# A change to a kernel

A Trainium2 kernel in Tile for eight cores. Each change is traced through the code before it is run; then its result is given, and at the end why.

## The inputs

From the reference program:

~~~python
kernel_name = 'mk_sandwich_d1_jaxref_r4_aecb24'
~~~

The reference program's inputs, by name, type and shape, before any split over the cores:

~~~text
L0_attn_hidden: bfloat16 [2, 2048, 256]
L0_attn_norm1_w: bfloat16 [256]
L0_attn_norm2_w: bfloat16 [256]
L0_attn_g_wq: bfloat16 [256, 256]
L0_attn_g_kv_down: bfloat16 [256, 64]
L0_attn_g_k_up: bfloat16 [64, 64]
L0_attn_g_v_up: bfloat16 [64, 64]
L0_attn_g_wo: bfloat16 [256, 256]
L0_attn_l_wq: bfloat16 [256, 256]
L0_attn_l_wk: bfloat16 [256, 64]
L0_attn_l_wv: bfloat16 [256, 64]
L0_attn_l_wo: bfloat16 [256, 256]
L0_ffn_w_gate: bfloat16 [704, 256]
L0_ffn_w_up: bfloat16 [704, 256]
L0_ffn_w_down: bfloat16 [256, 704]
~~~

## The kernel

This version passes the check below.

~~~python
import ml_dtypes
import numpy as np
import concourse.bass as bass
from concourse import mybir
F32 = mybir.dt.float32
BF = mybir.dt.bfloat16
HF = mybir.dt.float16
I32 = mybir.dt.int32
ACT = mybir.ActivationFunctionType
ALU = mybir.AluOpType
AX = mybir.AxisListType
ALL = ("core_a", "core_b", "hbm")
GRP = ("core_b", "hbm")
GROUPS = [list(range(8))]
NEG = -1e30
def input_shard_spec():
    return {
        "L0_attn_g_wq": (None, GRP),
        "L0_attn_g_k_up": (None, GRP),
        "L0_attn_g_v_up": (None, GRP),
        "L0_ffn_w_gate": (ALL, None),
        "L0_ffn_w_up": (ALL, None),
        "L0_ffn_w_down": (ALL, None),
    }
def _rope(pos, base):
    inv = 1.0 / base ** (np.arange(0, 16, 2, dtype=np.float32) / 16)
    f = pos.astype(np.float32)[:, None] * inv[None, :].astype(np.float32)
    return np.repeat(np.cos(f), 2, axis=1), np.repeat(np.sin(f), 2, axis=1)
def _consts():
    p = np.arange(128)
    ident = np.eye(128, dtype=np.float32)
    diag = np.where(p[None, :] >= p[:, None], 0.0, NEG).astype(np.float32)
    t = np.arange(64)
    kpos = p
    d = (64 + t)[None, :] - kpos[:, None]
    loc = np.where((d >= 0) & (d < 64), 0.0, NEG)
    first = loc.copy()
    first[:64] = NEG
    locm = np.concatenate([first] + [loc] * 7, 0).astype(np.float32)
    cb = np.concatenate([ident, diag, loc], 1).astype(ml_dtypes.bfloat16)
    cg, sg = _rope(np.arange(2048), 1000000.0)
    cg = cg.reshape(16, 128, 16).transpose(1, 0, 2).reshape(128, 256)
    sg = sg.reshape(16, 128, 16).transpose(1, 0, 2).reshape(128, 256)
    qpos = np.concatenate([64 + t, 64 + t])
    parts = [cg, sg]
    for ps in (qpos, kpos):
        c, s = _rope(ps, 10000.0)
        parts += [c, s]
    cf = np.concatenate(parts, 1).astype(np.float32)
    return cb, cf, locm.astype(ml_dtypes.bfloat16)
def bc(ap, axis, n):
    a = ap.unsqueeze(axis)
    s = list(a.shape)
    s[axis] = n
    return a.to_broadcast(s)
def kernel(tc, ins, outs):
    nc = tc.nc
    V, S, G, T = nc.vector, nc.scalar, nc.gpsimd, nc.tensor
    hid = ins["L0_attn_hidden"]
    out = outs[0]
    pid = nc.sync.partition_id()
    batch = pid // 4
    cbn, cfn, lmn = _consts()
    d_cb = nc.inline_tensor(cbn, name="c_bf")
    d_cf = nc.inline_tensor(cfn, name="c_f32")
    d_lm = nc.inline_tensor(lmn, name="c_lm")
    from contextlib import ExitStack
    es = ExitStack()
    with es:
        cp = es.enter_context(tc.sbuf_pool(name="const", bufs=1))
        wk = es.enter_context(tc.sbuf_pool(name="work", bufs=2))
        pp = es.enter_context(tc.sbuf_pool(name="probs", bufs=4))
        ps_s = es.enter_context(tc.psum_pool(name="ps_s", bufs=2))
        ps_o = es.enter_context(tc.psum_pool(name="ps_o", bufs=1))
        ps_m = es.enter_context(tc.psum_pool(name="ps_m", bufs=2))
        ps_z = es.enter_context(tc.psum_pool(name="ps_z", bufs=1))
        S.preload_act_table_set("natural_log_exp_and_others")
        def misc(dt=F32, cols=512):
            return ps_m.tile([128, cols], dt, name="m", tag="m")
        xg = [cp.tile([128, 4, 256], BF, name=f"xg{c}") for c in range(4)]
        for c in range(4):
            nc.sync.dma_start(
                out=xg[c][:],
                in_=hid[bass.ds(batch, 1), c * 512:(c + 1) * 512, :].rearrange("o (t p) d -> p (o t) d", p=128),
            )
        cb = cp.tile([128, 320], BF, name="cb")
        S.dma_start(out=cb[:], in_=d_cb[:, :])
        identh = cp.tile([128, 128], HF, name="identh")
        V.tensor_copy(identh[:], cb[:, 0:128])
        ident, diag, locm = cb[:, 0:128], cb[:, 128:256], cb[:, 256:320]
        w_in = cp.tile([128, 2, 128], BF, name="w_in")
        S.dma_start(out=w_in[:, :, 0:64], in_=ins["L0_attn_g_wq"][:, :].rearrange("(k p) n -> p k n", p=128))
        S.dma_start(out=w_in[:, :, 64:128], in_=ins["L0_attn_g_kv_down"][:, :].rearrange("(k p) n -> p k n", p=128))
        kvu = cp.tile([64, 32], BF, name="kvu")
        nc.sync.dma_start(out=kvu[:, 0:16], in_=ins["L0_attn_g_k_up"][:, :])
        nc.sync.dma_start(out=kvu[:, 16:32], in_=ins["L0_attn_g_v_up"][:, :])
        nw = cp.tile([128, 4], BF, name="nw")
        G.dma_start(out=nw[:, 0:2], in_=ins["L0_attn_norm1_w"][:].rearrange("(k p) -> p k", p=128))
        G.dma_start(out=nw[:, 2:4], in_=ins["L0_attn_norm2_w"][:].rearrange("(k p) -> p k", p=128))
        cf = cp.tile([128, 576], F32, name="cf")
        G.dma_start(out=cf[:], in_=d_cf[:, :])
        Cg = cf[:, 0:256].rearrange("p (t d) -> p t d", d=16)
        Sg = cf[:, 256:512].rearrange("p (t d) -> p t d", d=16)
        tabs = [cf[:, 512 + 16 * i:528 + 16 * i] for i in range(4)]
        lw_in = cp.tile([128, 2, 384], BF, name="lw_in")
        for nm, a, b in (("l_wq", 0, 256), ("l_wk", 256, 320), ("l_wv", 320, 384)):
            G.dma_start(out=lw_in[:, :, a:b], in_=ins["L0_attn_" + nm][:, :].rearrange("(k p) n -> p k n", p=128))
        gwo = cp.tile([64, 4, 256], BF, name="gwo")
        G.dma_start(out=gwo[:], in_=ins["L0_attn_g_wo"][:, :].rearrange("(g p) n -> p g n", p=64))
        lwo = cp.tile([128, 2, 256], BF, name="lwo")
        lwo_d = ins["L0_attn_l_wo"][:, :].rearrange("(gi i d) n -> gi d i n", i=2, d=16)
        for gi in range(8):
            nc.sync.dma_start(out=lwo[gi * 16:(gi + 1) * 16], in_=lwo_d[gi])
        wf = cp.tile([128, 2, 256], BF, name="wf")
        nc.sync.dma_start(out=wf[0:88, 0, :], in_=ins["L0_ffn_w_gate"][:, :])
        nc.sync.dma_start(out=wf[0:88, 1, :], in_=ins["L0_ffn_w_up"][:, :])
        wd = cp.tile([128, 176], BF, name="wd")
        nc.sync.dma_start(out=wd[:], in_=ins["L0_ffn_w_down"][:, :].flatten().rearrange("(p f) -> p f", f=176))
        lm0 = cp.tile([128, 64], BF, name="lm0")
        nc.sync.dma_start(out=lm0[:], in_=d_lm[bass.ds(pid * 128, 128), :])
        xm = cp.tile([128, 2, 4, 256], BF, name="xm")
        first = nc.s_assert_within((pid - (pid + 7) // 8) * 64, 0, 384)
        def rows(b, start, n, nch):
            return bass.AP(hid[b].tensor, start * 256 + b * 2048 * 256, [[256, n], [512 * 256, nch], [1, 256]])
        for b in range(2):
            bs = slice(b * 64, b * 64 + 64)
            nc.sync.dma_start(out=xm[bs, 1], in_=rows(b, pid * 64, 64, 4))
            nc.sync.dma_start(out=xm[bs, 0, 0:1, :], in_=rows(b, first, 64, 1))
            nc.sync.dma_start(out=xm[bs, 0, 1:4, :], in_=rows(b, pid * 64 + 448, 64, 3))
        KT = cp.tile([128, 4, 2048], HF, name="KT")
        G.memset(KT[:].rearrange("p a b -> p (a b)").bitcast(F32), 0.0)
        QT = cp.tile([128, 2048], HF, name="QT")
        VA = cp.tile([128, 16, 17], BF, name="VA")
        G.memset(VA[:], 1.0)
        qtok = [cp.tile([128, 4, 128], HF, name=f"qtok{c}") for c in range(4)]
        ktok = [cp.tile([128, 4, 128], HF, name=f"ktok{i}") for i in range(2)]
        for q in qtok + ktok:
            V.memset(q[:].rearrange("p a b -> p (a b)").bitcast(F32), 0.0)
        for q in ktok:
            V.memset(q[:].rearrange("p t (h d) -> p t h d", d=32)[:, :, :, 16:17], 1.0)
        OT = cp.tile([64, 2112], BF, name="OT")
        G.memset(OT[:, 0:64], 0.0)
        qlt = cp.tile([128, 4, 128], HF, name="qlt")
        klt = cp.tile([128, 2, 128], HF, name="klt")
        for q in (qlt, klt):
            V.memset(q[:].rearrange("p a b -> p (a b)").bitcast(F32), 0.0)
        V.memset(klt[:].rearrange("p b (g d) -> p b g d", d=32)[:, :, :, 16:17], 1.0)
        VL = cp.tile([128, 2, 4, 17], BF, name="VL")
        G.memset(VL[:], 1.0)
        nwf = cp.tile([128, 4], F32, name="nwf")
        V.tensor_copy(nwf[:], nw[:])
        W1 = cp.tile([128, 2, 176], HF, name="W1")
        pk = misc(BF, 1024)
        for k in range(2):
            T.transpose(pk[0:64, k * 128:(k + 1) * 128], w_in[:, k, 64:128], ident)
        kvT = cp.tile([64, 256], BF, name="kvT")
        V.tensor_copy(kvT[:], pk[0:64, 0:256])
        pw = misc()
        for k in range(2):
            T.matmul(pw[:, k * 32:(k + 1) * 32], lhsT=kvT[:, k * 128:(k + 1) * 128], rhs=kvu[:], start=True, stop=True)
        for k in range(2):
            V.tensor_copy(W1[:, k, 0:64], w_in[:, k, 0:64])
            V.tensor_copy(W1[:, k, 64:80], pw[:, k * 32:k * 32 + 16])
            V.tensor_copy(W1[:, k, 160:176], pw[:, k * 32 + 16:k * 32 + 32])
        def swap(dst, src):
            d = dst.rearrange("p k (n two) -> p k n two", two=2)
            s = src.rearrange("p k (n two) -> p k n two", two=2)
            V.tensor_scalar(d[:, :, :, 0], s[:, :, :, 1], -1.0, None, ALU.mult)
            V.tensor_copy(d[:, :, :, 1], s[:, :, :, 0])
        swap(W1[:, :, 80:160], W1[:, :, 0:80])
        def rsqrt(dst, src, scale, bias):
            S.activation(dst, src, ACT.Ln, bias=bias, scale=scale)
            S.activation(dst, dst, ACT.Exp, scale=-0.5)
        cbias = {}
        def biasc(v):
            if v not in cbias:
                b = cp.tile([128, 1], F32, name=f"bias{len(cbias)}")
                V.memset(b[:], v)
                cbias[v] = b
            return cbias[v][:]
        def pre(c):
            st = wk.tile([128, 4, 6], F32, name="st", tag="st")
            mv = wk.tile([128, 4, 2], F32, name="mv", tag="mv")
            for t in range(4):
                V.bn_stats(st[:, t, :], xg[c][:, t, :])
                V.bn_aggr(mv[:, t, :], st[:, t, :])
            s1 = wk.tile([128, 4], F32, name="s1", tag="s1")
            rsqrt(s1[:], mv[:, :, 1], 1.0 + 1e-6, biasc(1e-11))
            a = wk.tile([128, 4, 256], HF, name="a", tag="a")
            aT = wk.tile([128, 2, 4, 128], HF, name="aT", tag="aT")
            pt = misc(HF, 1024)
            for t in range(4):
                V.tensor_scalar(a[:, t, :], xg[c][:, t, :], mv[:, t, 0:1], s1[:, t:t + 1], ALU.subtract, ALU.mult)
                for k in range(2):
                    i = k * 4 + t
                    T.transpose(pt[:, i * 128:(i + 1) * 128], a[:, t, k * 128:(k + 1) * 128], identh[:])
            S.activation(aT[:, 0].rearrange("p a b -> p (a b)"), pt[:, 0:512], ACT.Copy, scale=nwf[:, 0:1])
            V.tensor_scalar(aT[:, 1].rearrange("p a b -> p (a b)"), pt[:, 512:1024], nwf[:, 1:2], None, ALU.mult)
            ss = wk.tile([128, 4, 5], F32, name="ss", tag="ss")
            rot = wk.tile([128, 4, 80], F32, name="rot", tag="rot")
            for hf in range(2):
                pq = misc()
                pqv = pq[:].rearrange("p (t n) -> p t n", n=256)
                for tt in range(2):
                    t = hf * 2 + tt
                    for k in range(2):
                        T.matmul(pqv[:, tt, 0:176], lhsT=aT[:, k, t, :], rhs=W1[:, k, :], start=(k == 0), stop=(k == 1))
                sq = wk.tile([128, 2, 80], F32, name="sq", tag="sq")
                S.activation(sq[:], pqv[:, :, 0:80], ACT.Square)
                S.copy(VA[:, c * 4 + hf * 2:c * 4 + hf * 2 + 2, 0:16], pqv[:, :, 160:176])
                V.tensor_reduce(ss[:, hf * 2:hf * 2 + 2, :], sq[:].rearrange("p t (h d) -> p t h d", d=16), AX.X, ALU.add)
                tsl = slice(c * 4 + hf * 2, c * 4 + hf * 2 + 2)
                t1 = wk.tile([128, 2, 80], F32, name="t1", tag="t1")
                t2 = wk.tile([128, 2, 80], F32, name="t2", tag="t2")
                v4 = lambda x: x.rearrange("p t (h d) -> p t h d", d=16)
                V.tensor_tensor(v4(t1[:]), v4(pqv[:, :, 0:80]), bc(Cg[:, tsl, :], 2, 5), ALU.mult)
                V.tensor_tensor(v4(t2[:]), v4(pqv[:, :, 80:160]), bc(Sg[:, tsl, :], 2, 5), ALU.mult)
                V.tensor_tensor(rot[:, hf * 2:hf * 2 + 2, :], t1[:], t2[:], ALU.add)
            r = wk.tile([128, 4, 5], F32, name="r", tag="r")
            rsqrt(r[:], ss[:], 1.0 / 16, biasc(1e-6))
            q4 = qtok[c][:].rearrange("p t (h d) -> p t h d", d=32)
            k4 = ktok[c % 2][:].rearrange("p t (h d) -> p t h d", d=32)
            r4 = rot[:].rearrange("p t (h d) -> p t h d", d=16)
            for t in range(4):
                V.tensor_tensor(q4[:, t, :, 0:16], r4[:, t, 0:4, :], bc(r[:, t, 0:4], 2, 16), ALU.mult)
            kh = wk.tile([128, 4, 16], HF, name="kh", tag="kh")
            V.tensor_tensor(kh[:], r4[:, :, 4, :], bc(r[:, :, 4], 2, 16), ALU.mult)
            for t in range(4):
                G.tensor_copy(k4[:, t, :, 0:16], bc(kh[:, t, :], 1, 4))
            pq = misc(HF, 1024)
            for t in range(4):
                T.transpose(pq[:, t * 128:(t + 1) * 128], qtok[c][:, t, :], identh[:])
                T.transpose(pq[:, 512 + t * 128:512 + (t + 1) * 128], ktok[c % 2][:, t, :], identh[:])
            V.tensor_copy(QT[:, c * 512:(c + 1) * 512], pq[:, 0:512])
            for h in range(4):
                hs = slice(h * 32, h * 32 + 32)
                if h % 2:
                    V.tensor_copy(KT[hs, h, c * 512:(c + 1) * 512], pq[hs, 512:1024])
                else:
                    S.copy(KT[hs, h, c * 512:(c + 1) * 512], pq[hs, 512:1024])
        def attend(c):
            segs = []
            for kt in range(4 * c):
                for h in range(4):
                    segs.append([(kt, h, 0)])
            b0 = 4 * c
            for h in range(4):
                segs.append([(b0, h, 0)])
            for h in range(4):
                segs.append([(b0 + 1, h, 128), (b0 + 3, h, 384)])
            for h in (0, 2):
                segs.append([(b0 + 2, h, 256), (b0 + 2, h + 1, 256)])
            oacc = ps_o.tile([128, 16, 32], F32, name="oacc", tag="oacc")
            for u in range(0, len(segs), 2):
                sc = ps_s.tile([128, 1024], F32, name="sc", tag="sc")
                pr = pp.tile([128, 1024], HF, name="pr", tag="pr")
                todo = []
                for s2 in range(2):
                    col = s2 * 512
                    for kt, h, q0 in segs[u + s2]:
                        w = 512 - q0
                        dg = kt >= b0
                        T.matmul(sc[:, col:col + w], lhsT=KT[:, h, kt * 128:(kt + 1) * 128],
                                 rhs=QT[:, c * 512 + q0:(c + 1) * 512], start=True, stop=not dg, skip_group_check=True)
                        if dg:
                            T.matmul(sc[:, col:col + 128], lhsT=ident, rhs=diag, start=False, stop=True, skip_group_check=True)
                        for j in range(q0 // 128, 4):
                            todo.append((col + j * 128 - q0, kt, h, j))
                        col += w
                S.activation(pr[:], sc[:], ACT.Exp, scale=0.25)
                for n, (col, kt, h, j) in enumerate(todo):
                    T.matmul(oacc[:, j * 4 + h, 0:17], lhsT=pr[:, col:col + 128], rhs=VA[:, kt, :],
                             start=(u == 0 and n == 0), stop=(kt == b0 + j), skip_group_check=True)
            rl = wk.tile([128, 16], F32, name="rl", tag="rl")
            V.reciprocal(rl[:], oacc[:, :, 16])
            on = wk.tile([128, 16, 16], BF, name="on", tag="on")
            V.tensor_tensor(on[:], oacc[:, :, 0:16], bc(rl[:], 2, 16), ALU.mult)
            po = misc(BF, 1024)
            for j in range(4):
                T.transpose(po[0:64, j * 128:(j + 1) * 128], on[:, j * 4:(j + 1) * 4, :].rearrange("p a b -> p (a b)"), ident)
            V.tensor_copy(OT[:, 64 + c * 512:64 + (c + 1) * 512], po[0:64, 0:512])
        rx = [cp.tile([64, 8, 128], BF, name=f"rx{c}") for c in range(4)]
        def exchange(c):
            base = OT[:, c * 512:c * 512 + 128]
            src = bass.AP(base.tensor, base.offset, [list(base.ap[0]), [64, 8], [1, 128]])
            with tc.collective(replica_groups=GROUPS, shared_outs=[rx[c][:]], sems=1) as cc:
                inc = cc.remote_dma_broadcast_einops(rx[c][:], src, remote_sem=cc.sems[0], rearrange="R p S n -> S p R n")
                cc.wait_inc(cc.sems[0], inc, acquire=[rx[c][:]])
        def quant(dst, src, p, nb, tag):
            n = nb * 16
            am = wk.tile([128, 44], F32, name="am", tag="am")[:, 0:nb]
            iv = wk.tile([128, 44], F32, name="iv", tag="iv")[:, 0:nb]
            v = wk.tile([128, 44, 16], F32, name="qv", tag="qv")[:, 0:nb]
            m = wk.tile([128, 704], F32, name="qm", tag="qm")[:, 0:n]
            vf = v[:].rearrange("p b d -> p (b d)")
            V.tensor_reduce(am[0:p], src, AX.X, ALU.max, apply_absolute_value=True)
            V.tensor_scalar(am[0:p], am[0:p], (1.0 + 2.0 ** -22) / 6.0, 1e-12, ALU.mult, ALU.max)
            V.reciprocal(iv[0:p], am[0:p])
            V.tensor_tensor(v[0:p], src, bc(iv[0:p], 2, 16), ALU.mult)
            V.tensor_scalar(m[0:p].bitcast(I32), vf[0:p].bitcast(I32), 0x7F800000, None, ALU.bitwise_and)
            V.tensor_scalar(m[0:p], m[0:p], 1.0, 1.5 * 2.0 ** 22, ALU.max, ALU.mult)
            V.tensor_tensor(vf[0:p], vf[0:p], m[0:p], ALU.add)
            V.tensor_tensor(vf[0:p], vf[0:p], m[0:p], ALU.subtract)
            V.tensor_tensor(dst, v[0:p], bc(am[0:p], 2, 16), ALU.mult)
        WQ = cp.tile([128, 8, 608], HF, name="WQ")
        def ffn_weights():
            wfq = cp.tile([128, 2, 256], HF, name="wfq")
            wdq = cp.tile([128, 176], HF, name="wdq")
            b16 = lambda x: x.rearrange("p (b d) -> p b d", d=16)
            quant(b16(wfq[0:88].rearrange("p a b -> p (a b)")), b16(wf[0:88].rearrange("p a b -> p (a b)")), 88, 32, "w")
            quant(b16(wdq[:]), b16(wd[:]), 128, 11, "d")
            mine = cp.tile([128, 608], HF, name="wmine")
            G.memset(mine[:, 352:608], 0.0)
            pt = misc(HF, 1024)
            for m in range(2):
                for k in range(2):
                    i = m * 2 + k
                    T.transpose(pt[:, i * 88:(i + 1) * 88], wfq[0:88, m, k * 128:(k + 1) * 128], identh[0:88, 0:88])
            V.tensor_copy(mine[:, 0:352], pt[:, 0:352])
            pt = misc(HF, 1024)
            for u in range(2):
                T.transpose(pt[0:88, u * 128:(u + 1) * 128], wdq[:, u * 88:(u + 1) * 88], identh[:])
            for u in range(2):
                V.tensor_copy(mine[0:88, 352 + u * 128:480 + u * 128].rearrange("p (q n) -> p q n", q=4),
                              pt[0:88, u * 128:(u + 1) * 128].rearrange("p (n q) -> p q n", q=4))
            with tc.collective(replica_groups=GROUPS, shared_outs=[WQ[:]], sems=1) as cc:
                inc = cc.remote_dma_broadcast_einops(WQ[:], mine[:], remote_sem=cc.sems[0], repeat="R p n -> S p R n")
                cc.wait_inc(cc.sems[0], inc, acquire=[WQ[:]])
        WL = cp.tile([128, 2, 704], BF, name="WL")
        def local_weights():
            G.tensor_copy(WL[:, :, 0:256], lw_in[:, :, 0:256])
            G.tensor_copy(WL[:, :, 512:576], lw_in[:, :, 256:320])
            G.tensor_copy(WL[:, :, 640:704], lw_in[:, :, 320:384])
            swap(WL[:, :, 256:512], WL[:, :, 0:256])
            swap(WL[:, :, 576:640], WL[:, :, 512:576])
        res_all = [cp.tile([128, 8, 256], BF, name=f"res{c}") for c in range(4)]
        def ln_stats(src, n):
            st = wk.tile([128, n, 6], F32, name="lst", tag=f"lst{n}")
            mv = wk.tile([128, n, 2], F32, name="lmv", tag=f"lmv{n}")
            rs = wk.tile([128, n], F32, name="lrs", tag=f"lrs{n}")
            for t in range(n):
                V.bn_stats(st[:, t, :], src[t])
                V.bn_aggr(mv[:, t, :], st[:, t, :])
            rsqrt(rs[:], mv[:, :, 1], 1.0, biasc(1e-5))
            return mv, rs
        def post(c):
            xs = [xm[:, 0, c, :], xm[:, 1, c, :]]
            mv, rs = ln_stats(xs, 2)
            x1 = wk.tile([128, 2, 256], F32, name="x1", tag="x1")
            for t in range(2):
                V.tensor_scalar(x1[:, t, :], xs[t], mv[:, t, 0:1], rs[:, t:t + 1], ALU.subtract, ALU.mult)
            pz = ps_z.tile([128, 512], F32, name="pz", tag="pz")
            for t in range(2):
                for b in range(2):
                    for g in range(4):
                        T.matmul(pz[b * 64:b * 64 + 64, t * 256:(t + 1) * 256], lhsT=rx[c][:, b * 4 + g, t * 64:(t + 1) * 64],
                                 rhs=gwo[:, g, :], start=(g == 0), stop=(g == 3 and t == 0), skip_group_check=True)
            y = wk.tile([128, 2, 256], F32, name="y", tag="y")
            V.tensor_tensor(y[:].rearrange("p a b -> p (a b)"), pz[:], x1[:].rearrange("p a b -> p (a b)"), ALU.add)
            ssy = wk.tile([128, 2], F32, name="ssy", tag="ssy")
            junk = wk.tile([128, 256], BF, name="junk", tag="junk")
            for h in range(2):
                S.activation(junk[:], y[:, h, :], ACT.Square, accum_out=ssy[:, h:h + 1])
            s2 = wk.tile([128, 2], F32, name="s2", tag="s2")
            rsqrt(s2[:], ssy[:], 1.0 / 256, biasc(1e-6))
            a2 = wk.tile([128, 2, 256], HF, name="a2", tag="a2")
            for h in range(2):
                V.tensor_scalar(a2[:, h, :], y[:, h, :], s2[:, h:h + 1], None, ALU.mult)
            pt = misc(HF, 1024)
            a2T = wk.tile([128, 2, 2, 2, 64], HF, name="a2T", tag="a2T")
            for k in range(2):
                for t in range(2):
                    o = (k * 2 + t) * 128
                    T.transpose(pt[:, o:o + 128], a2[:, t, k * 128:(k + 1) * 128], identh[:])
            p5 = pt[:, 0:512].rearrange("p (k t b n) -> p k b t n", k=2, t=2, b=2)
            for k in range(2):
                V.tensor_scalar(a2T[:, k], p5[:, k], nwf[:, 2 + k:3 + k], None, ALU.mult)
            pq = misc()
            for b in range(2):
                for k in range(2):
                    T.matmul(pq[b * 64:b * 64 + 64, :], lhsT=a2T[:, k, b, 1, :], rhs=WL[:, k, 0:512], start=(k == 0), stop=(k == 1))
            pk = misc()
            for b in range(2):
                for k in range(2):
                    T.matmul(pk[:, b * 192:(b + 1) * 192], lhsT=a2T[:, k, b].rearrange("p t n -> p (t n)"), rhs=WL[:, k, 512:704],
                             start=(k == 0), stop=(k == 1))
            pkv = pk[:, 0:384].rearrange("p (b n) -> p b n", b=2)
            sq = wk.tile([128, 24, 16], F32, name="lsq", tag="lsq")
            S.activation(sq[:, 0:16, :].rearrange("p a b -> p (a b)"), pq[:, 0:256], ACT.Square)
            S.activation(sq[:, 16:24, :].rearrange("p (b g) d -> p b (g d)", b=2), pkv[:, :, 0:64], ACT.Square)
            V.tensor_copy(VL[:, :, :, 0:16], pkv[:, :, 128:192].rearrange("p b (g d) -> p b g d", d=16))
            ssl = wk.tile([128, 24], F32, name="ssl", tag="ssl")
            V.tensor_reduce(ssl[:], sq[:], AX.X, ALU.add)
            rl = wk.tile([128, 24], F32, name="lr", tag="lr")
            rsqrt(rl[:], ssl[:], 1.0 / 16, biasc(1e-6))
            t1 = wk.tile([128, 24, 16], F32, name="lt1", tag="lt1")
            t2 = wk.tile([128, 24, 16], F32, name="lt2", tag="lt2")
            h16 = lambda x: x.rearrange("p (h d) -> p h d", d=16)
            V.tensor_tensor(t1[:, 0:16, :], h16(pq[:, 0:256]), bc(tabs[0], 1, 16), ALU.mult)
            V.tensor_tensor(t2[:, 0:16, :], h16(pq[:, 256:512]), bc(tabs[1], 1, 16), ALU.mult)
            bg = lambda x: x.rearrange("p (b g) d -> p b g d", b=2)
            kd = lambda x: x.rearrange("p b (g d) -> p b g d", d=16)
            b4 = lambda x: bc(bc(x, 1, 4), 1, 2)
            V.tensor_tensor(bg(t1[:, 16:24, :]), kd(pkv[:, :, 0:64]), b4(tabs[2]), ALU.mult)
            V.tensor_tensor(bg(t2[:, 16:24, :]), kd(pkv[:, :, 64:128]), b4(tabs[3]), ALU.mult)
            V.tensor_tensor(t1[:], t1[:], t2[:], ALU.add)
            for i in range(4):
                V.tensor_tensor(qlt[:, i, :].rearrange("p (g d) -> p g d", d=32)[:, :, 0:16],
                                t1[:, 0:16, :].rearrange("p (g i) d -> p g i d", i=4)[:, :, i, :],
                                bc(rl[:, 0:16].rearrange("p (g i) -> p g i", i=4)[:, :, i], 2, 16), ALU.mult)
            V.tensor_tensor(klt[:].rearrange("p b (g d) -> p (b g) d", d=32)[:, :, 0:16], t1[:, 16:24, :], bc(rl[:, 16:24], 2, 16), ALU.mult)
            pt = misc(HF, 1024)
            for i in range(4):
                T.transpose(pt[:, i * 128:(i + 1) * 128], qlt[:, i, :], identh[:])
            for b in range(2):
                T.transpose(pt[:, 512 + b * 128:640 + b * 128], klt[:, b, :], identh[:])
            qkT = wk.tile([128, 6, 128], HF, name="qkT", tag="qkT")
            V.tensor_copy(qkT[:].rearrange("p a b -> p (a b)"), pt[:, 0:768])
            mask = lm0[:] if c == 0 else locm
            pl = wk.tile([128, 4, 512], HF, name="pl", tag="pl")
            for g in range(4):
                gs = slice(g * 32, g * 32 + 32)
                sc = misc()
                T.matmul(sc[:].rearrange("p (a q) -> p a q", q=64), lhsT=ident, rhs=bc(mask, 1, 8), start=True, stop=False, skip_group_check=True)
                for b in range(2):
                    T.matmul(sc[:, b * 256:(b + 1) * 256], lhsT=qkT[gs, 4 + b, :], rhs=qkT[gs, 0:4, b * 64:(b + 1) * 64],
                             start=False, stop=True, skip_group_check=True)
                S.activation(pl[:, g, :], sc[:], ACT.Exp, scale=0.25)
            ol = misc()
            olv = ol[:].rearrange("p (a n) -> p a n", n=32)
            for b in range(2):
                for g in range(4):
                    for i1 in range(2):
                        T.matmul(olv[:, b * 8 + g * 2 + i1, 0:17], lhsT=pl[:, g, b * 256 + i1 * 128:b * 256 + (i1 + 1) * 128],
                                 rhs=VL[:, b, g, :], start=True, stop=True, skip_group_check=True)
            rr = wk.tile([128, 16], F32, name="lrr", tag="lrr")
            V.reciprocal(rr[:], olv[:, :, 16])
            on = wk.tile([128, 2, 128], BF, name="lon", tag="lon")
            V.tensor_tensor(on[:].rearrange("p b (a d) -> p (b a) d", d=16), olv[:, :, 0:16], bc(rr[:], 2, 16), ALU.mult)
            pt = misc(BF, 1024)
            for b in range(2):
                T.transpose(pt[:, b * 128:(b + 1) * 128], on[:, b, :], ident)
            oT = wk.tile([128, 2, 2, 64], BF, name="loT", tag="loT")
            V.tensor_copy(oT[:], pt[:, 0:256].rearrange("p (b i q) -> p i b q", b=2, i=2))
            for i2 in range(2):
                T.matmul(pz[:, 256:512], lhsT=oT[:, i2].rearrange("p b q -> p (b q)"), rhs=lwo[:, i2, :], start=False, stop=(i2 == 1), skip_group_check=True)
            z = wk.tile([128, 256], F32, name="z", tag="z")
            V.tensor_tensor(z[:], pz[:, 256:512], x1[:, 1, :], ALU.add)
            mv, rs = ln_stats([z[:]], 1)
            V.tensor_scalar(z[:], z[:], mv[:, 0, 0:1], rs[:, 0:1], ALU.subtract, ALU.mult)
            x2 = wk.tile([128, 256], F32, name="x2", tag="x2")
            V.tensor_tensor(x2[:], z[:], xm[:, 1, c, :], ALU.add)
            mv, rs = ln_stats([x2[:]], 1)
            x3 = wk.tile([128, 256], F32, name="x3", tag="x3")
            V.tensor_scalar(x3[:], x2[:], mv[:, 0, 0:1], rs[:, 0:1], ALU.subtract, ALU.mult)
            xq = wk.tile([128, 256], HF, name="xq", tag="xq")
            quant(h16(xq[:]), h16(x3[:]), 128, 16, "x")
            pt = misc(HF, 1024)
            for k in range(2):
                T.transpose(pt[:, k * 128:(k + 1) * 128], xq[:, k * 128:(k + 1) * 128], identh[:])
            xqT = wk.tile([128, 2, 128], HF, name="xqT", tag="xqT")
            V.tensor_copy(xqT[:].rearrange("p a b -> p (a b)"), pt[:, 0:256])
            hh = wk.tile([128, 704], F32, name="hh", tag="hh")
            for n2 in range(2):
                pg, pu = misc(), misc()
                for m, dst in ((0, pg), (1, pu)):
                    for k in range(2):
                        T.matmul(dst[:, 0:352].rearrange("p (r n) -> p r n", r=4), lhsT=xqT[:, k, :],
                                 rhs=WQ[:, n2 * 4:(n2 + 1) * 4, (m * 2 + k) * 88:(m * 2 + k + 1) * 88], start=(k == 0), stop=(k == 1))
                e = wk.tile([128, 352], F32, name="e", tag="e")
                S.activation(e[:], pg[:, 0:352], ACT.Exp, scale=-1.0)
                V.tensor_scalar(e[:], e[:], 2.0 ** 63, None, ALU.min)
                S.activation(e[:], e[:], ACT.Ln, bias=1.0)
                S.activation(e[:], e[:], ACT.Exp, scale=-1.0)
                V.scalar_tensor_tensor(e[:], pg[:, 0:352], -40.0, e[:], ALU.max, ALU.mult)
                V.tensor_tensor(hh[:, n2 * 352:(n2 + 1) * 352], e[:], pu[:, 0:352], ALU.mult)
            hq = wk.tile([128, 704], BF, name="hq", tag="hq")
            quant(h16(hq[:]), h16(hh[:]), 128, 44, "h")
            pt = misc(BF, 1024)
            for i in range(8):
                T.transpose(pt[0:88, i * 128:(i + 1) * 128], hq[:, i * 88:(i + 1) * 88], ident)
            hT = wk.tile([88, 8, 128], BF, name="hT", tag="hT")
            V.tensor_copy(hT[:].rearrange("p a b -> p (a b)"), pt[0:88, :])
            pf = misc()
            for i in range(8):
                q, u = i // 2, i % 2
                T.matmul(pf[:, 0:256].rearrange("p (r n) -> p r n", r=8), lhsT=hT[:, i, :],
                         rhs=WQ[0:88, :, 352 + u * 128 + q * 32:352 + u * 128 + (q + 1) * 32], start=(i == 0), stop=(i == 7))
            f = wk.tile([128, 256], F32, name="f", tag="f")
            V.tensor_copy(f[:], pf[:, 0:256])
            mv, rs = ln_stats([f[:]], 1)
            V.tensor_scalar(f[:], f[:], mv[:, 0, 0:1], rs[:, 0:1], ALU.subtract, ALU.mult)
            res = wk.tile([128, 256], BF, name="res", tag="res")
            V.tensor_tensor(res[:], f[:], x2[:], ALU.add)
            with tc.collective(replica_groups=GROUPS, shared_outs=[res_all[c][:]], sems=1) as cc:
                inc = cc.remote_dma_broadcast_einops(res_all[c][:], res[:], remote_sem=cc.sems[0], repeat="R p n -> S p R n")
                cc.wait_inc(cc.sems[0], inc, acquire=[res_all[c][:]])
            for b in range(2):
                nc.sync.dma_start(out=out[b, c * 512:(c + 1) * 512, :].rearrange("(s t) d -> t s d", t=64),
                                  in_=res_all[c][b * 64:(b + 1) * 64])
        for c in range(4):
            pre(c)
        local_weights()
        ffn_weights()
        attend(0)
        exchange(0)
        for c in range(1, 4):
            post(c - 1)
            attend(c)
            exchange(c)
        post(3)
~~~

## The check

Each version is built for the chip and then run in the instruction-level simulator with its race detector on. The run must end, and the outputs must be finite and agree with the reference within bounds. A version can fail by a data race, a semaphore race, a deadlock, NaN or inf, wrong values, a read of memory that it has not written, or a refusal by the build. The simulator fills memory that was never written with NaN and refuses most reads of bytes that still belong to an earlier tile. Tile gives a tile its slot at its first write; tiles of one tag take their slots in the order in which the code first writes them, while other ready work may be reordered; a deadlock over slots is found when the kernel is built.

## Change 1, to the kernel above

~~~diff
--- before.py
+++ after.py
@@ -490,22 +490,25 @@
             V.tensor_copy(f[:], pf[:, 0:256])
             mv, rs = ln_stats([f[:]], 1)
             V.tensor_scalar(f[:], f[:], mv[:, 0, 0:1], rs[:, 0:1], ALU.subtract, ALU.mult)
-            res = wk.tile([128, 256], BF, name="res", tag="res")
+            res = cp.tile([128, 256], BF, name=f"myres{c}")
             V.tensor_tensor(res[:], f[:], x2[:], ALU.add)
+            return res
+        def gather(c, res):
             with tc.collective(replica_groups=GROUPS, shared_outs=[res_all[c][:]], sems=1) as cc:
                 inc = cc.remote_dma_broadcast_einops(res_all[c][:], res[:], remote_sem=cc.sems[0], repeat="R p n -> S p R n")
                 cc.wait_inc(cc.sems[0], inc, acquire=[res_all[c][:]])
             for b in range(2):
                 nc.sync.dma_start(out=out[b, c * 512:(c + 1) * 512, :].rearrange("(s t) d -> t s d", t=64),
                                   in_=res_all[c][b * 64:(b + 1) * 64])
-        for c in range(4):
+        for c in (3, 0, 1, 2):
             pre(c)
         local_weights()
         ffn_weights()
-        attend(0)
-        exchange(0)
-        for c in range(1, 4):
-            post(c - 1)
+        results = {}
+        for c in (3, 2, 1, 0):
             attend(c)
             exchange(c)
-        post(3)
+        for c in (3, 2, 1, 0):
+            results[c] = post(c)
+        for c in (3, 2, 1, 0):
+            gather(c, results[c])
~~~

### Trace

1. The diff, hunk by hunk.
 - `res` leaves `wk` (tag "res", 2 slots) for `cp` as `myres{c}`: four tiles [128, 256] BF, 512 bytes a partition each.
 - `post(c)` ends with `return res`. The collective into `res_all[c]` and the two output DMAs move into `gather(c, res)`.
 - The `pre` loop runs as 3, 0, 1, 2 instead of 0, 1, 2, 3. This touches `ktok[c % 2]`, `QT`, `KT`, `VA` and the "m" PSUM tag.
 - `attend`/`exchange` run as 3, 2, 1, 0, all before any `post`. This touches `OT`, `rx[c]` and the tags "oacc", "sc", "pr", "m".
 - `post` then runs as 3, 2, 1, 0, followed by four `gather` calls in the same order.

2. Space for `myres`. The old "res" tag cost 2 × 512 = 1024 bytes a partition; the new tiles cost 4 × 512 = 2048. Growth is 1024 bytes, which is small. The names `myres0` to `myres3` are distinct, so each has its own slot in a `bufs=1` pool and none waits for a release. `V.tensor_tensor(res[:], f[:], x2[:], ALU.add)` writes all 256 columns before `gather` reads them. No slot cycle arises here.

3. Is the order 3, 0, 1, 2 safe for `ktok`? The indices are `c % 2` = 1, 0, 1, 0. Trip c=3 writes `ktok[1]` columns 0:16 of each 32 and transposes it; trip c=1 rewrites it, and the write has to follow the earlier transposes, a dependency that Tile records per tile. Column 16 stays at the 1.0 from the memset. `QT[:, c*512:(c+1)*512]`, `KT[hs, h, c*512:...]` and `VA[:, c*4...]` use absolute c, so all four ranges are filled: 1536:2048 first, then 0:512, 512:1024, 1024:1536. The RoPE slice `tsl` is also absolute. The order changes nothing in the values.

4. Does `attend(3)`, now first, have its inputs? It visits kt = 0..11 off the diagonal and 12..15 on it. All sixteen key tiles come from the four `pre` calls, which precede it. Segment counts: 48 + 4 + 4 + 2 = 58, an even number, so the pairs `segs[u]`, `segs[u+1]` close. For c=0 the count is 10, also even. The `oacc` start flag is set only at u=0, n=0, and clears the bank once; later groups overwrite clear columns, as the Trainium skill states under "PSUM — Partial Sum Buffer". Descending c leaves this per-call state untouched.

5. Who writes the `OT` bytes that `exchange(c)` reads? The writers are `G.memset(OT[:, 0:64], 0.0)` and `V.tensor_copy(OT[:, 64 + c * 512:64 + (c + 1) * 512], po[0:64, 0:512])`. By c:
 - attend(0): columns 64..575
 - attend(1): 576..1087
 - attend(2): 1088..1599
 - attend(3): 1600..2111
 The reader is `base = OT[:, c * 512:c * 512 + 128]` with the pattern `[[64, 8], [1, 128]]`: the offsets are c·512 + S·64 + n, for S = 0..7 and n = 0..127. The last offset is c·512 + 448 + 127 = c·512 + 575. So exchange(c) reads c·512 .. c·512+575, which is 576 columns, 64 more than attend(c) writes.

6. First trip of the new loop, c=3. `attend(3)` has written 1600..2111. `exchange(3)` reads 1536..2111. Columns 1536..1599 belong to attend(2), which the code places after this exchange. Can Tile reorder attend(2) ahead? Program order makes attend(2)'s copy a write after that read, so Tile holds the write behind the read; it does not become a producer for it. `OT` is a `cp` tile with only columns 0:64 set by the memset, so 1536..1599 have no writer before the read on any schedule.

7. Middle trips. exchange(2) reads 1024..1599; 1024..1087 belong to attend(1), not yet traced. exchange(1) reads 512..1087; 512..575 belong to attend(0), not yet traced. Last trip, exchange(0): reads 0..575, with 0..63 from the memset and 64..575 from attend(0), all written. In the earlier order 0, 1, 2, 3 the halo always came from the preceding attend; three of the four trips now lack it.

8. Where do the unwritten bytes go? Block S=0, n=0..63 holds them, and the rearrange "S p R n" sends that block to destination core 0 in `rx[3][:, R, 0:64]`. `post(3)` there uses `rx[c][:, b*4+g, t*64:(t+1)*64]` with t=0 as lhsT, giving `pz` columns 0:256, then `y[:, 0]`, the local keys and values, and `res`. The mask `lm0` that hides the first 64 keys applies only when c == 0, so for c = 1..3 it does not hide them. The fill NaN would travel on into the output, unless the read is rejected sooner.

9. Remaining places. Four exchanges write distinct `rx[c]`, each with its own semaphore and `acquire`, and the posts read them afterwards. `qlt`, `klt`, `VL` are reused across posts as before; their constant columns remain. `gather` writes distinct `res_all[c]` and disjoint output rows, and reads its own `myres{c}`. Every core traces the collectives in the same order. No race, semaphore fault or slot wait is visible.

10. Forecast. The fault of step 6 is certain on every schedule: the first exchange reads 64 columns of `OT` that nothing has written. NaN downstream on core 0 is its consequence and comes later. The version is expected to fail by a read of memory never written.

Verdict before the run: it reads memory that it has not written, or goes out of bounds (chance of passing: 3 in 100).

### Result

The version read memory that it had not written, or went out of bounds.

~~~text
concourse.bass_interp.WorkerFailure: Worker process crashed during simulation: 1 (exit code 1), 2 (exit code 1), 3 (exit code 1), 4 (exit code 1), 5 (exit code 1), 6 (exit code 1), 7 (exit code 1), 8 (exit code 1)
Worker 1 raised RuntimeError: Attempt to read data for sbuf tensor OT_212 (id: 32) accessed memory that's partially uninitialized
(The other workers' errors are in this exception's `raised`, and on stderr.)
~~~

## Trying a fix

Steps 5 to 7 already found this fault. "OT_212" is the tile `OT`, and "partially uninitialized" fits `exchange(3)`: of columns 1536..2111, the first 64 lack their writer, `attend(2)`. Each `exchange(c)` must follow `attend(c - 1)`; delaying it by one trip keeps the descending order.

~~~diff
--- before.py
+++ after.py
@@ -508,5 +508,7 @@
         for c in (3, 2, 1, 0):
             attend(c)
-            exchange(c)
+            if c < 3:
+                exchange(c + 1)
+        exchange(0)
         for c in (3, 2, 1, 0):
             results[c] = post(c)
~~~

Now `exchange(3)`, `exchange(2)` and `exchange(1)` each follow the attend that fills their first 64 columns, and `exchange(0)` has the memset and `attend(0)`. All four still precede every post. Later attends write columns disjoint from those already sent, no tile is added, and every core keeps one collective order. The remaining risk is a fault behind the early crash, in the batched posts or gathers; none shows in the code. Chance of passing: 90 in 100.

The patched version passed the check.

The run confirms that each sent column now has its writer first, and that no fault behind the early stop fails the check; the patched version was not run on a chip. The patch cures the fault. It keeps the descending order and gives up only sending chunks 3, 2 and 1 before the next attend. "Each `exchange(c)` must follow `attend(c - 1)`" holds for c = 1 to 3; for c = 0 the memset is the writer. No other place needs mending.

## Why change 1 failed

The rule is that a range read across a chunk border needs its writer earlier in program order; Tile orders a later write behind the read and never makes it the producer. The halo comes from the source pattern `[[64, 8], [1, 128]]`, whose blocks overlap by 64 columns. Before the change the ascending calls of `attend` and `exchange` protected it.

On a chip (not run) the push would send whatever those bytes held to core 0. There `post(3)` uses `rx[c][:, b * 4 + g, t * 64:(t + 1) * 64]` with t = 0, and `lm0` replaces `locm` only at c = 0, so the code does not mask all of the first 64 keys: wrong output rows.

The trace in hindsight. The forecast was right. Steps 5 and 6 decided it, and step 7's ranges and step 4's 58 and 10 segments also hold. Step 7's words that in the earlier order the halo "always came from the preceding attend" are false for c = 0, where it came from the memset of `OT[:, 0:64]`; the finding does not rest on them. The first result settles that the checker refuses the read itself, before the NaN path of step 8 could show. It left step 9's finding of no race open, because the run stopped at this read. The patched version ran to the end with the same `pre` order, posts and gathers, and the check reported no race, semaphore fault or deadlock in it.

To carry over. When a loop over chunks is reordered, compare the range each chunk reads with the range it writes; a read that reaches into the neighbouring chunk must come after the write of that chunk, so it fixes the order of the loop or has to be delayed until that write.
